# Layer norm of x plus adjacency times dropped-out x

A Trainium2 kernel in raw Bass, and a series of changes to it. Each change is traced through the code, then its result is given.

The host cuts the adjacency into blocks, which sync loads into the three slots of `adj_ring` for twelve full groups of five row tiles and then piece by piece for a tail of three row tiles and one row tile. The tensor engine multiplies 64 tiles of `x_drop` with each group, even tiles into PSUM partitions 0 to 63 and odd tiles into 64 to 127, and counts each used slot or piece in `adj_used`. The vector engine copies the sums to `acc_sb`, the tensor engine turns them back and adds the halves by a matmul with `twofold`, and the vector engine adds `x_nat` and normalises, with the square root on the scalar engine. The last row tile is instead summed with its `x_nat` in the PSUM tensor `final`. Semaphores alone order the engines: loads after the first group's wait on `adj_used`, products on the load semaphores, and the transposing matmuls on `acc_copied`.

## The reference

~~~python
import numpy as np
import jax
import jax.numpy as jnp
def _softmax(x, axis=-1):
    return jax.nn.softmax(x, axis=axis)
def _gelu(x):
    return jax.nn.gelu(x, approximate=True)
def _silu(x):
    return jax.nn.silu(x)
def _sigmoid(x):
    return jax.nn.sigmoid(x)
def _layernorm(x, axis=-1, eps=1e-05):
    m = jnp.mean(x, axis=axis, keepdims=True)
    v = jnp.var(x, axis=axis, keepdims=True)
    return (x - m) / jnp.sqrt(v + eps)
def _scatter_add(tgt, idx, src, axis=0):
    return tgt.at[idx].add(src)
def _segment_sum(src, seg, n):
    return jax.ops.segment_sum(src, seg, n)
kernel_name = 'mk_adj_resnorm_d1_adj_r2_46d33d'
def setup_inputs(seed: int=0):
    np.random.seed(seed)
    _w = jnp.asarray
    def _rec_inputs():
        import jax
        import jax.numpy as jnp
        _gk = jax.random.key(seed)
        x = -0.000929 + 1 * jax.random.normal(jax.random.fold_in(_gk, 1), (8192, 64), jnp.float32)
        _a = jax.random.bernoulli(jax.random.fold_in(_gk, 2), 0.000488281, (8192, 8192))
        _a = jnp.logical_or(_a, jnp.swapaxes(_a, -1, -2))
        _a = jnp.logical_or(_a, jnp.eye(8192, dtype=bool))
        _af = _a.astype(jnp.float32)
        _af = _af * jax.random.uniform(jax.random.fold_in(_gk, 3), (8192, 8192), jnp.float32, 0.05, 1)
        adj = _af
        return (x, adj)
    x, adj = _rec_inputs()
    def _L0_gnn_setup():
        import jax, jax.numpy as jnp
        import numpy as np
        P_DROP = 0.1
        key = jax.random.key(seed)
        k1, k2, k3 = jax.random.split(key, 3)
        N, D = (8192, 64)
        x = jax.random.normal(k1, (N, D), dtype=jnp.float32)
        adj = jax.random.uniform(k2, (N, N), dtype=jnp.float32)
        u = jax.random.uniform(k3, (N, D), dtype=jnp.float32)
        return {'x': x, 'adj': adj, 'u': u}
    _L0_gnn_all = _L0_gnn_setup()
    _L0_gnn_in = {k: v for k, v in _L0_gnn_all.items() if k in ('u',)}
    del _L0_gnn_all
    return {'x': x, 'adj': adj, 'L0_gnn_u': _L0_gnn_in['u']}
def reference(x, adj, L0_gnn_u):
    import jax
    import jax.numpy as jnp
    def _L0_gnn_ref(x, adj, u):
        import jax, jax.numpy as jnp
        import numpy as np
        P_DROP = 0.1
        keep = (u >= P_DROP).astype(x.dtype)
        x_drop = x * keep / (1.0 - P_DROP)
        return jnp.matmul(adj, x_drop)
    x = _layernorm(x + _L0_gnn_ref(x, adj, L0_gnn_u), axis=-1)
    return x
_drawn_inputs = setup_inputs
def setup_inputs(seed=0):
    import zlib
    import numpy as np
    out = dict(_drawn_inputs(seed))
    spreads = {}
    factors = {}
    for name, (base, spread) in spreads.items():
        noise = np.random.default_rng([zlib.crc32(name.encode()), seed]).standard_normal(out[name].shape)
        drawn = base * np.exp(spread * noise) if base else spread * noise
        out[name] = jnp.asarray(drawn.astype(out[name].dtype))
    for name, factor in factors.items():
        out[name] = (out[name] * factor).astype(out[name].dtype)
    return out
~~~

## The kernel

This version passes the check below.

~~~python
import concourse.bass as bass
from concourse import mybir
from contextlib import ExitStack
N = 8192
D = 64
P = 128
KT = N // P
P_DROP = 0.1
EPS = 1e-5
R = 5
FULL = 12
TILE = R * P
SLOT_TILES = [24, 24, 16]
SLOT_FIRST = [sum(SLOT_TILES[:s]) for s in range(len(SLOT_TILES))]
SLOTS = len(SLOT_TILES)
MAIN = FULL * SLOTS
RING = KT * TILE
COLS = TILE // 2
SPLIT = TILE // COLS
TAIL = [(3, [24, 16, 10, 8, 6]), (1, [20, 18, 14, 8, 4])]
LAST = len(TAIL) - 1
FIRST_ROW = [FULL * R + sum(rows for rows, _ in TAIL[:n]) for n in range(len(TAIL))]
FIRST_PIECE = [sum(len(tiles) for _, tiles in TAIL[:n]) for n in range(len(TAIL))]
X_PARTS = 4
PART = KT * D // X_PARTS
PT = KT // X_PARTS
assert FULL * R + sum(rows for rows, _ in TAIL) == KT
assert all(sum(tiles) == KT for _, tiles in TAIL) and sum(SLOT_TILES) == KT
def pieces(n):
    rows, tiles = TAIL[n]
    at = sum(TAIL[m][0] for m in range(n)) * KT * P
    out = []
    for i, count in enumerate(tiles):
        before = sum(tiles[:i])
        out.append((before, count, at + before * rows * P, count * rows * P))
    return out
def build(nc: bass.Bass, xu: bass.AP, adj: bass.AP, out: bass.AP):
    fp32 = mybir.dt.float32
    ALU = mybir.AluOpType
    ACT = mybir.ActivationFunctionType
    out_rows = out.rearrange("(p t) d -> p (t d)", p=P)
    adj_main = adj[0:FULL * P * RING].rearrange("(g c) -> g c", g=FULL)
    def slot_block(s):
        first, width = SLOT_FIRST[s] * TILE * P, SLOT_TILES[s] * TILE * P
        return adj_main[:, first:first + width].rearrange("g (p c) -> g p c", p=P)
    def tail_block(start, width):
        first = (FULL * RING + start) * P
        return adj[first:first + width * P].rearrange("(p c) -> p c", p=P)
    with ExitStack() as ctx:
        def sb(name, shape):
            return ctx.enter_context(nc.sbuf_tensor(name, shape, fp32))
        def sem(name):
            return ctx.enter_context(nc.semaphore(name))
        def ps(name, cols):
            return ctx.enter_context(nc.psum_tensor(name, [P, cols], fp32))
        adj_ring = sb("adj_ring", [P, RING])
        x_and_u = sb("x_and_u", [P, 2 * KT * D])
        x_nat = x_and_u[:, 0:KT * D]
        x_drop = x_and_u[:, KT * D:2 * KT * D]
        normed = x_nat
        identity = sb("identity", [P, P])
        twofold = sb("twofold", [P, D])
        eps = sb("eps", [P, 1])
        acc_sb = sb("acc_sb", [P, TILE])
        summed = sb("summed", [P, R * D])
        stats = sb("stats", [P, R, 6])
        gap = sb("gap", [P, R])
        within = sb("within", [P, R])
        between = sb("between", [P, R])
        squares = sb("squares", [P, R])
        twice_mean = sb("twice_mean", [P, R])
        mean = sb("mean", [P, R])
        std = sb("std", [P, R])
        rstd = sb("rstd", [P, R])
        mean_var = sb("mean_var", [P, 2])
        acc = [ps(f"acc{b}", 512) for b in range(SPLIT)]
        tail_acc = [ps(f"tail_acc{n}", 512) for n in range(len(TAIL))]
        back = ps("back", 512)
        final = ps("final", 512)
        x_loaded = sem("x_loaded")
        chunk_loaded = [sem(f"chunk_loaded{s}") for s in range(SLOTS)]
        piece_loaded = [[sem(f"piece_loaded{n}_{i}") for i in range(len(tiles))]
                        for n, (_, tiles) in enumerate(TAIL)]
        adj_used = sem("adj_used")
        kept_ready = sem("kept_ready")
        drop_ready = sem("drop_ready")
        zeros_ready = sem("zeros_ready")
        identity_ready = sem("identity_ready")
        twofold_ready = sem("twofold_ready")
        acc_copied = sem("acc_copied")
        back_ready = sem("back_ready")
        sum_ready = sem("sum_ready")
        stats_ready = sem("stats_ready")
        gap_ready = sem("gap_ready")
        parts_ready = sem("parts_ready")
        between_ready = sem("between_ready")
        squares_ready = sem("squares_ready")
        eps_ready = sem("eps_ready")
        std_ready = sem("std_ready")
        rstd_ready = sem("rstd_ready")
        normed_ready = sem("normed_ready")
        final_ready = sem("final_ready")
        final_stats = sem("final_stats")
        final_var = sem("final_var")
        out_stored = sem("out_stored")
        block = ctx.enter_context(nc.Block())
        @block.sync
        def _(sp):
            def load(s, group):
                first, width = SLOT_FIRST[s] * TILE, SLOT_TILES[s] * TILE
                sp.dma_start(adj_ring[:, first:first + width], slot_block(s)[group]).then_inc(chunk_loaded[s], 16)
            sp.dma_start(x_and_u[:], xu).then_inc(x_loaded, 16)
            for s in range(SLOTS):
                load(s, 0)
            with sp.Fori(1, FULL) as group:
                for s in range(SLOTS):
                    sp.wait_ge(adj_used, (group - 1) * SLOTS + s + 1)
                    load(s, group)
            for n in range(len(TAIL)):
                for i, (_, _, at, width) in enumerate(pieces(n)):
                    slot = sum(at + width > first * TILE for first in SLOT_FIRST)
                    sp.wait_ge(adj_used, MAIN - SLOTS + slot)
                    sp.dma_start(adj_ring[:, at:at + width], tail_block(at, width)).then_inc(piece_loaded[n][i], 16)
            sp.wait_ge(normed_ready, FULL)
            cols = slice(0, FULL * R * D)
            sp.dma_start(out_rows[:, cols], normed[:, cols]).then_inc(out_stored, 16)
            sp.wait_ge(normed_ready, FULL + LAST)
            cols = slice(FULL * R * D, (KT - 1) * D)
            sp.dma_start(out_rows[:, cols], normed[:, cols]).then_inc(out_stored, 16)
        @block.gpsimd
        def _(pool):
            nc.gpsimd.memset(eps[:], EPS).then_inc(eps_ready, 1)
            nc.gpsimd.memset(identity[:], 0.0).then_inc(zeros_ready, 1)
            pool.wait_ge(zeros_ready, 1)
            nc.gpsimd.affine_select(out=identity[:], in_=identity[:], compare_op=ALU.not_equal, fill=1.0,
                                    base=0, pattern=[[-1, P]], channel_multiplier=1).then_inc(identity_ready, 1)
            pool.wait_ge(identity_ready, 1)
            nc.gpsimd.tensor_tensor(twofold[:], identity[:, 0:D], identity[:, D:P], ALU.add).then_inc(twofold_ready, 1)
        @block.scalar
        def _(act):
            def root(n, rows):
                act.wait_ge(squares_ready, n + 1)
                nc.scalar.activation(std[:, 0:rows], squares[:, 0:rows], ACT.Sqrt, scale=1.0 / D,
                                     bias=eps[:]).then_inc(std_ready, 1)
            act.wait_ge(eps_ready, 1)
            with act.Fori(0, FULL) as g:
                root(g, R)
            for n in range(LAST):
                root(FULL + n, TAIL[n][0])
            act.wait_ge(final_var, 1)
            nc.scalar.activation(std[:, 0:1], mean_var[:, 1:2], ACT.Sqrt, bias=eps[:]).then_inc(std_ready, 1)
            act.wait_ge(normed_ready, FULL + LAST + 1)
            cols = slice((KT - 1) * D, KT * D)
            act.dma_start(out_rows[:, cols], normed[:, cols]).then_inc(out_stored, 16)
            act.wait_ge(out_stored, 16 * 3)
        @block.tensor
        def _(pe):
            def product(into, cols, at, t):
                h = t % 2
                return nc.tensor.matmul(into[h * D:(h + 1) * D, 0:cols], x_drop[:, t * D:(t + 1) * D],
                                        adj_ring[:, at:at + cols], start=(t < 2), stop=(t >= KT - 2))
            def turn_back(rows, done):
                pe.wait_ge(acc_copied, done + 1)
                for r in range(rows):
                    last = nc.tensor.matmul(back[:, r * D:(r + 1) * D], acc_sb[:, r * P:(r + 1) * P], twofold[:],
                                            start=True, stop=True)
                last.then_inc(back_ready, 1)
            pe.wait_ge(twofold_ready, 1)
            with pe.Fori(0, FULL) as g:
                for s in range(SLOTS):
                    pe.wait_ge(chunk_loaded[s], (g + 1) * 16)
                    for pair in range(SLOT_FIRST[s], SLOT_FIRST[s] + SLOT_TILES[s], 2):
                        if pair % PT == 0:
                            pe.wait_ge(drop_ready, pair // PT + 1)
                        for b in range(SPLIT):
                            for t in (pair, pair + 1):
                                last = product(acc[b], COLS, t * TILE + b * COLS, t)
                    last.then_inc(adj_used, 1)
                turn_back(R, g)
            for n, (rows, _) in enumerate(TAIL):
                for i, (before, count, at, _) in enumerate(pieces(n)):
                    pe.wait_ge(piece_loaded[n][i], 16)
                    for t in range(before, before + count):
                        col = at + (t - before) * rows * P
                        last = product(tail_acc[n], rows * P, col, t)
                    last.then_inc(adj_used, 1)
                    if n == LAST and i == 0:
                        turn_back(TAIL[n - 1][0], FULL + n - 1)
                        nc.tensor.matmul(final[:, 0:D], identity[:], x_nat[:, (KT - 1) * D:KT * D],
                                         start=True, stop=False)
            pe.wait_ge(acc_copied, FULL + LAST + 1)
            nc.tensor.matmul(final[:, 0:D], acc_sb[:, 0:P], twofold[:], start=False, stop=True).then_inc(final_ready, 1)
        @block.vector
        def _(dve):
            def take(into, cols, used):
                dve.wait_ge(adj_used, used)
                for b, part in enumerate(into):
                    last = nc.vector.tensor_copy(acc_sb[:, b * cols:(b + 1) * cols], part[:, 0:cols])
                last.then_inc(acc_copied, 1)
            def normalise(n, row, rows):
                dve.wait_ge(back_ready, n + 1)
                nc.vector.tensor_tensor(summed[:, 0:rows * D], back[:, 0:rows * D], x_nat[:, bass.ds(row * D, rows * D)],
                                        ALU.add).then_inc(sum_ready, 1)
                dve.wait_ge(sum_ready, n + 1)
                for r in range(rows):
                    last = nc.vector.bn_stats(stats[:, r, :], summed[:, r * D:(r + 1) * D])
                last.then_inc(stats_ready, 1)
                m0, q0, m1, q1 = (stats[:, 0:rows, i] for i in (1, 2, 4, 5))
                dve.wait_ge(stats_ready, n + 1)
                nc.vector.tensor_tensor(gap[:, 0:rows], m0, m1, ALU.subtract).then_inc(gap_ready, 1)
                nc.vector.tensor_tensor(within[:, 0:rows], q0, q1, ALU.add)
                nc.vector.tensor_tensor(twice_mean[:, 0:rows], m0, m1, ALU.add).then_inc(parts_ready, 1)
                dve.wait_ge(gap_ready, n + 1)
                nc.vector.scalar_tensor_tensor(out=between[:, 0:rows], in0=gap[:, 0:rows], scalar=D / 4,
                                               in1=gap[:, 0:rows], op0=ALU.mult, op1=ALU.mult
                                               ).then_inc(between_ready, 1)
                dve.wait_ge(parts_ready, n + 1)
                nc.vector.tensor_scalar(mean[:, 0:rows], twice_mean[:, 0:rows], 0.5, None, ALU.mult)
                dve.wait_ge(between_ready, n + 1)
                nc.vector.tensor_tensor(squares[:, 0:rows], within[:, 0:rows], between[:, 0:rows],
                                        ALU.add).then_inc(squares_ready, 1)
                dve.wait_ge(std_ready, n + 1)
                nc.vector.reciprocal(rstd[:, 0:rows], std[:, 0:rows]).then_inc(rstd_ready, 1)
                dve.wait_ge(rstd_ready, n + 1)
                for r in range(rows):
                    last = nc.vector.tensor_scalar(normed[:, bass.ds((row + r) * D, D)], summed[:, r * D:(r + 1) * D],
                                                   mean[:, r:r + 1], rstd[:, r:r + 1],
                                                   ALU.subtract, ALU.mult)
                last.then_inc(normed_ready, 1)
                dve.wait_ge(normed_ready, n + 1)
            dve.wait_ge(x_loaded, 16)
            for i in range(X_PARTS):
                cols = slice(i * PART, (i + 1) * PART)
                nc.vector.scalar_tensor_tensor(out=x_drop[:, cols], in0=x_drop[:, cols], scalar=P_DROP,
                                               in1=x_nat[:, cols], op0=ALU.is_ge, op1=ALU.mult
                                               ).then_inc(kept_ready, 1)
                dve.wait_ge(kept_ready, i + 1)
                nc.vector.tensor_scalar(x_drop[:, cols], x_drop[:, cols], 1.0 / (1.0 - P_DROP), None,
                                        ALU.mult).then_inc(drop_ready, 1)
            with dve.Fori(0, FULL) as g:
                take(acc, COLS, (g + 1) * SLOTS)
                normalise(g, g * R, R)
            for n in range(LAST):
                rows = TAIL[n][0]
                take([tail_acc[n]], rows * P, MAIN + FIRST_PIECE[n] + len(TAIL[n][1]))
                normalise(FULL + n, FIRST_ROW[n], rows)
            take([tail_acc[LAST]], P, MAIN + FIRST_PIECE[LAST] + len(TAIL[LAST][1]))
            dve.wait_ge(final_ready, 1)
            nc.vector.bn_stats(stats[:, 0, :], final[:, 0:D]).then_inc(final_stats, 1)
            dve.wait_ge(final_stats, 1)
            nc.vector.bn_aggr(mean_var[:], stats[:, 0, :]).then_inc(final_var, 1)
            dve.wait_ge(std_ready, FULL + LAST + 1)
            nc.vector.reciprocal(rstd[:, 0:1], std[:, 0:1]).then_inc(rstd_ready, 1)
            dve.wait_ge(rstd_ready, FULL + LAST + 1)
            nc.vector.tensor_scalar(normed[:, (KT - 1) * D:KT * D], final[:, 0:D], mean_var[:, 0:1], rstd[:, 0:1],
                                    ALU.subtract, ALU.mult).then_inc(normed_ready, 1)
def kernel(x, adj, L0_gnn_u):
    import numpy as np
    import concourse.bacc as bacc
    from concourse.bass_utils import run_bass_kernel_spmd
    x, adj, u = np.asarray(x), np.asarray(adj), np.asarray(L0_gnn_u)
    by_row = adj.reshape(P, KT, P, KT).transpose(1, 3, 2, 0)
    blocks = np.empty(N * N, adj.dtype)
    def put(first, row, rows, before, count):
        part = by_row[row:row + rows, before:before + count].transpose(2, 1, 0, 3)
        blocks[first:first + part.size].reshape(part.shape)[...] = part
    for g in range(FULL):
        for s, (before, count) in enumerate(zip(SLOT_FIRST, SLOT_TILES)):
            put((g * RING + before * TILE) * P, g * R, R, before, count)
    for n, (rows, _) in enumerate(TAIL):
        for before, count, at, _ in pieces(n):
            put((FULL * RING + at) * P, FIRST_ROW[n], rows, before, count)
    x_and_u = np.concatenate([x.reshape(P, KT * D), u.reshape(P, KT * D)], axis=1)
    arrays = {"xu": x_and_u, "adj_blocks": blocks}
    nc = bacc.Bacc("TRN2", target_bir_lowering=False, num_devices=1)
    args = [nc.dram_tensor(name, a.shape, mybir.dt.from_np(a.dtype), kind="ExternalInput").ap()
            for name, a in arrays.items()]
    out = nc.dram_tensor("out", (N, D), mybir.dt.float32, kind="ExternalOutput").ap()
    build(nc, *args, out)
    r = run_bass_kernel_spmd(nc, [arrays], core_ids=[0])
    return r.results[0]["out"]
~~~

## The check

Each version is built for the chip and then run in the instruction-level simulator with its race detector on. The run must end, and the outputs must be finite and agree with the reference within bounds. A version can fail by a data race (a PSUM bank conflict among them), a semaphore race, a deadlock, NaN or inf, wrong values, a read of memory that it has not written, or a refusal by the build. The simulator fills memory that was never written with NaN and refuses most reads of bytes that still belong to an earlier tile.

## Change 1, to the kernel above

~~~diff
--- before.py
+++ after.py
@@ -7,15 +7,18 @@
 KT = N // P
 P_DROP = 0.1
 EPS = 1e-5
-R = 5
-FULL = 12
+R = 4
+FULL = 15
 TILE = R * P
 SLOT_TILES = [24, 24, 16]
 SLOT_FIRST = [sum(SLOT_TILES[:s]) for s in range(len(SLOT_TILES))]
 SLOTS = len(SLOT_TILES)
+LAST_TILES = [24, 20, 12, 8]
+LAST_FIRST = [sum(LAST_TILES[:i]) for i in range(len(LAST_TILES))]
+WAITS = sorted(set(SLOT_FIRST + LAST_FIRST))
 MAIN = FULL * SLOTS
 RING = KT * TILE
-COLS = TILE // 2
+COLS = TILE
 SPLIT = TILE // COLS
 TAIL = [(3, [24, 16, 10, 8, 6]), (1, [20, 18, 14, 8, 4])]
 LAST = len(TAIL) - 1
@@ -25,7 +28,7 @@
 PART = KT * D // X_PARTS
 PT = KT // X_PARTS
 assert FULL * R + sum(rows for rows, _ in TAIL) == KT
-assert all(sum(tiles) == KT for _, tiles in TAIL) and sum(SLOT_TILES) == KT
+assert all(sum(tiles) == KT for _, tiles in TAIL) and sum(SLOT_TILES) == sum(LAST_TILES) == KT
 def pieces(n):
     rows, tiles = TAIL[n]
     at = sum(TAIL[m][0] for m in range(n)) * KT * P
@@ -39,12 +42,12 @@
     ALU = mybir.AluOpType
     ACT = mybir.ActivationFunctionType
     out_rows = out.rearrange("(p t) d -> p (t d)", p=P)
-    adj_main = adj[0:FULL * P * RING].rearrange("(g c) -> g c", g=FULL)
+    adj_main = adj[0:(FULL - 1) * P * RING].rearrange("(g c) -> g c", g=FULL - 1)
     def slot_block(s):
         first, width = SLOT_FIRST[s] * TILE * P, SLOT_TILES[s] * TILE * P
         return adj_main[:, first:first + width].rearrange("g (p c) -> g p c", p=P)
-    def tail_block(start, width):
-        first = (FULL * RING + start) * P
+    def block_of(group, start, width):
+        first = (group * RING + start) * P
         return adj[first:first + width * P].rearrange("(p c) -> p c", p=P)
     with ExitStack() as ctx:
         def sb(name, shape):
@@ -60,6 +63,7 @@
         normed = x_nat
         identity = sb("identity", [P, P])
         twofold = sb("twofold", [P, D])
+        told = sb("told", [P, 1])
         eps = sb("eps", [P, 1])
         acc_sb = sb("acc_sb", [P, TILE])
         summed = sb("summed", [P, R * D])
@@ -79,6 +83,8 @@
         final = ps("final", 512)
         x_loaded = sem("x_loaded")
         chunk_loaded = [sem(f"chunk_loaded{s}") for s in range(SLOTS)]
+        last_loaded = [sem(f"last_loaded{i}") for i in range(len(LAST_TILES))]
+        tiles_ready = sem("tiles_ready")
         piece_loaded = [[sem(f"piece_loaded{n}_{i}") for i in range(len(tiles))]
                         for n, (_, tiles) in enumerate(TAIL)]
         adj_used = sem("adj_used")
@@ -112,15 +118,20 @@
             sp.dma_start(x_and_u[:], xu).then_inc(x_loaded, 16)
             for s in range(SLOTS):
                 load(s, 0)
-            with sp.Fori(1, FULL) as group:
+            with sp.Fori(1, FULL - 1) as group:
                 for s in range(SLOTS):
                     sp.wait_ge(adj_used, (group - 1) * SLOTS + s + 1)
                     load(s, group)
+            for i, (before, count) in enumerate(zip(LAST_FIRST, LAST_TILES)):
+                at, width = before * TILE, count * TILE
+                slot = sum(at + width > first * TILE for first in SLOT_FIRST)
+                sp.wait_ge(adj_used, MAIN - 2 * SLOTS + slot)
+                sp.dma_start(adj_ring[:, at:at + width], block_of(FULL - 1, at, width)).then_inc(last_loaded[i], 16)
             for n in range(len(TAIL)):
                 for i, (_, _, at, width) in enumerate(pieces(n)):
                     slot = sum(at + width > first * TILE for first in SLOT_FIRST)
                     sp.wait_ge(adj_used, MAIN - SLOTS + slot)
-                    sp.dma_start(adj_ring[:, at:at + width], tail_block(at, width)).then_inc(piece_loaded[n][i], 16)
+                    sp.dma_start(adj_ring[:, at:at + width], block_of(FULL, at, width)).then_inc(piece_loaded[n][i], 16)
             sp.wait_ge(normed_ready, FULL)
             cols = slice(0, FULL * R * D)
             sp.dma_start(out_rows[:, cols], normed[:, cols]).then_inc(out_stored, 16)
@@ -142,9 +153,25 @@
                 act.wait_ge(squares_ready, n + 1)
                 nc.scalar.activation(std[:, 0:rows], squares[:, 0:rows], ACT.Sqrt, scale=1.0 / D,
                                      bias=eps[:]).then_inc(std_ready, 1)
+            def tell(before, count):
+                stretches = sum(before <= first < before + count for first in WAITS)
+                nc.scalar.activation(told[:], eps[:], ACT.Copy).then_inc(tiles_ready, stretches)
             act.wait_ge(eps_ready, 1)
-            with act.Fori(0, FULL) as g:
-                root(g, R)
+            for s in range(SLOTS):
+                act.wait_ge(chunk_loaded[s], 16)
+                tell(SLOT_FIRST[s], SLOT_TILES[s])
+            with act.Fori(1, FULL - 1) as g:
+                for s in range(SLOTS):
+                    act.wait_ge(chunk_loaded[s], (g + 1) * 16)
+                    tell(SLOT_FIRST[s], SLOT_TILES[s])
+                    if s == 0:
+                        root(g - 1, R)
+            for i in range(len(LAST_TILES)):
+                act.wait_ge(last_loaded[i], 16)
+                tell(LAST_FIRST[i], LAST_TILES[i])
+                if i == 0:
+                    root(FULL - 2, R)
+            root(FULL - 1, R)
             for n in range(LAST):
                 root(FULL + n, TAIL[n][0])
             act.wait_ge(final_var, 1)
@@ -168,8 +195,9 @@
             pe.wait_ge(twofold_ready, 1)
             with pe.Fori(0, FULL) as g:
                 for s in range(SLOTS):
-                    pe.wait_ge(chunk_loaded[s], (g + 1) * 16)
                     for pair in range(SLOT_FIRST[s], SLOT_FIRST[s] + SLOT_TILES[s], 2):
+                        if pair in WAITS:
+                            pe.wait_ge(tiles_ready, g * len(WAITS) + WAITS.index(pair) + 1)
                         if pair % PT == 0:
                             pe.wait_ge(drop_ready, pair // PT + 1)
                         for b in range(SPLIT):
@@ -265,7 +293,9 @@
         part = by_row[row:row + rows, before:before + count].transpose(2, 1, 0, 3)
         blocks[first:first + part.size].reshape(part.shape)[...] = part
     for g in range(FULL):
-        for s, (before, count) in enumerate(zip(SLOT_FIRST, SLOT_TILES)):
+        tiles = SLOT_TILES if g < FULL - 1 else LAST_TILES
+        for i, count in enumerate(tiles):
+            before = sum(tiles[:i])
             put((g * RING + before * TILE) * P, g * R, R, before, count)
     for n, (rows, _) in enumerate(TAIL):
         for before, count, at, _ in pieces(n):
~~~

The change moves to four-row groups with one 512-column accumulator, loads the last full group in four `LAST_TILES` pieces, and has the scalar engine announce landed tiles to the tensor engine through `tiles_ready`. Two things are to be checked: whether successive writes of `told` by `tell` are ordered against each other, and whether each `tiles_ready` count the tensor engine awaits implies that its stretch of `adj_ring` has landed.

The three calls of `tell` ahead of the loop each issue `nc.scalar.activation(told[:], eps[:], ACT.Copy)` onto one [128, 1] buffer. Between the first and the second stands only `act.wait_ge(chunk_loaded[s], 16)` with s = 1. That semaphore is filled by `load(1, 0)`, which sync issues without awaiting anything. The first activation increments only `tiles_ready`, and the scalar engine never waits on it. The second write of `told` therefore has no semaphore edge back to the first. Writes of `std` in `root` differ: each follows a `squares_ready` count that the vector engine raises after using the previous `std`.

`WAITS` is [0, 24, 44, 48, 56]. The slots add 1, 2 and 2, the last pieces 1, 1, 2 and 1, so every group adds 5 and each awaited count comes after its stretch's DMA wait. This place holds.

What decides is `told`: two unordered writes at the second `tell` of group 0, a data race. A chip would not be harmed, since nothing reads `told` and every write copies the same `eps`.

Verdict: it fails with a data race.

Result: the version failed with a data race.

~~~text
RaceCondition: Single-core race (core 0)
WRITE(told) without proper synchronization with prior op WRITE(told) which is Activation instruction #1, but this WRITE is only synchronized with Activation instructions through #0.
Prior Instruction I-137 : ACT Activation wait:S[chunk_loaded0]>=16 out=[dt.float32@told_set:[[1, 128], [1, 1]]] in=[dt.float32@eps_set:[[1, 128], [1, 1]], 0, 1, 0] func=ActivationFunctionType.Copy  update:S[tiles_ready]++1
Current Instruction I-139 : ACT Activation out=[dt.float32@told_set:[[1, 128], [1, 1]]] in=[dt.float32@eps_set:[[1, 128], [1, 1]], 0, 1, 0] func=ActivationFunctionType.Copy  update:S[tiles_ready]+=2
~~~

## Change 2, to the kernel above

~~~diff
--- before.py
+++ after.py
@@ -21,6 +21,8 @@
 LAST = len(TAIL) - 1
 FIRST_ROW = [FULL * R + sum(rows for rows, _ in TAIL[:n]) for n in range(len(TAIL))]
 FIRST_PIECE = [sum(len(tiles) for _, tiles in TAIL[:n]) for n in range(len(TAIL))]
+DIRECT = 2
+HALVED = KT - sum(TAIL[LAST][1][-DIRECT:])
 X_PARTS = 4
 PART = KT * D // X_PARTS
 PT = KT // X_PARTS
@@ -99,7 +101,6 @@
         std_ready = sem("std_ready")
         rstd_ready = sem("rstd_ready")
         normed_ready = sem("normed_ready")
-        final_ready = sem("final_ready")
         final_stats = sem("final_stats")
         final_var = sem("final_var")
         out_stored = sem("out_stored")
@@ -155,10 +156,10 @@
             act.wait_ge(out_stored, 16 * 3)
         @block.tensor
         def _(pe):
-            def product(into, cols, at, t):
+            def product(into, cols, at, t, end):
                 h = t % 2
                 return nc.tensor.matmul(into[h * D:(h + 1) * D, 0:cols], x_drop[:, t * D:(t + 1) * D],
-                                        adj_ring[:, at:at + cols], start=(t < 2), stop=(t >= KT - 2))
+                                        adj_ring[:, at:at + cols], start=(t < 2), stop=(t >= end - 2))
             def turn_back(rows, done):
                 pe.wait_ge(acc_copied, done + 1)
                 for r in range(rows):
@@ -174,7 +175,7 @@
                             pe.wait_ge(drop_ready, pair // PT + 1)
                         for b in range(SPLIT):
                             for t in (pair, pair + 1):
-                                last = product(acc[b], COLS, t * TILE + b * COLS, t)
+                                last = product(acc[b], COLS, t * TILE + b * COLS, t, KT)
                     last.then_inc(adj_used, 1)
                 turn_back(R, g)
             for n, (rows, _) in enumerate(TAIL):
@@ -182,14 +183,19 @@
                     pe.wait_ge(piece_loaded[n][i], 16)
                     for t in range(before, before + count):
                         col = at + (t - before) * rows * P
-                        last = product(tail_acc[n], rows * P, col, t)
+                        if n < LAST or t < HALVED:
+                            last = product(tail_acc[n], rows * P, col, t, KT if n < LAST else HALVED)
+                        else:
+                            last = nc.tensor.matmul(final[:, 0:D], adj_ring[:, col:col + P],
+                                                    x_drop[:, t * D:(t + 1) * D], start=False, stop=(t == KT - 1))
                     last.then_inc(adj_used, 1)
                     if n == LAST and i == 0:
                         turn_back(TAIL[n - 1][0], FULL + n - 1)
                         nc.tensor.matmul(final[:, 0:D], identity[:], x_nat[:, (KT - 1) * D:KT * D],
                                          start=True, stop=False)
-            pe.wait_ge(acc_copied, FULL + LAST + 1)
-            nc.tensor.matmul(final[:, 0:D], acc_sb[:, 0:P], twofold[:], start=False, stop=True).then_inc(final_ready, 1)
+                    if n == LAST and i == len(TAIL[n][1]) - 2:
+                        pe.wait_ge(acc_copied, FULL + LAST + 1)
+                        nc.tensor.matmul(final[:, 0:D], acc_sb[:, 0:P], twofold[:], start=False, stop=False)
         @block.vector
         def _(dve):
             def take(into, cols, used):
@@ -244,8 +250,8 @@
                 rows = TAIL[n][0]
                 take([tail_acc[n]], rows * P, MAIN + FIRST_PIECE[n] + len(TAIL[n][1]))
                 normalise(FULL + n, FIRST_ROW[n], rows)
-            take([tail_acc[LAST]], P, MAIN + FIRST_PIECE[LAST] + len(TAIL[LAST][1]))
-            dve.wait_ge(final_ready, 1)
+            take([tail_acc[LAST]], P, MAIN + FIRST_PIECE[LAST] + len(TAIL[LAST][1]) - DIRECT)
+            dve.wait_ge(adj_used, MAIN + FIRST_PIECE[LAST] + len(TAIL[LAST][1]))
             nc.vector.bn_stats(stats[:, 0, :], final[:, 0:D]).then_inc(final_stats, 1)
             dve.wait_ge(final_stats, 1)
             nc.vector.bn_aggr(mean_var[:], stats[:, 0, :]).then_inc(final_var, 1)
~~~

The change sends the products of the last two tail pieces straight into `final`, with `adj_ring` as stationary operand, and folds `acc_sb` in between them. Two things are to be checked: whether every matmul into `final` adds onto the group that the `identity` matmul opens, and whether `take` of `tail_acc[LAST]` waits for all products below `HALVED` without awaiting one that itself waits on `acc_copied`.

`final` is a 512-column PSUM tensor, one bank of its own. The `identity` matmul after piece 0 of the last tail block carries `start=True` and writes 128 partitions by 64 columns. The products of tiles 52 to 59, the `acc_sb` matmul and the products of tiles 60 to 63 follow in program order, all with `start=False` on these same partitions and columns. By the Trainium skill (PSUM — Partial Sum Buffer) a matmul without the start flag adds where the written bit is set, and among plain fp32 matmuls, the only kind here, only a start flag in that bank clears it. No other start touches this bank, so all of them add.

`HALVED` is 64 - 12 = 52, the end of piece 2. `adj_used` is then 36 + 5 + 3 = 44, which is what `take` awaits: 36 + 5 + 5 - 2. The tensor engine waits for `acc_copied` 14 only after piece 3, with `adj_used` at 45, so the copy can already run and supplies 14. The vector engine reads `final` at 46, the increment of the last product, behind every matmul into `final`.

Verdict: it passes the check.

Result: the version passed the check.

## Change 3, to the kernel above

~~~diff
--- before.py
+++ after.py
@@ -7,15 +7,18 @@
 KT = N // P
 P_DROP = 0.1
 EPS = 1e-5
-R = 5
-FULL = 12
+R = 4
+FULL = 15
 TILE = R * P
 SLOT_TILES = [24, 24, 16]
 SLOT_FIRST = [sum(SLOT_TILES[:s]) for s in range(len(SLOT_TILES))]
 SLOTS = len(SLOT_TILES)
+LAST_TILES = [24, 20, 12, 8]
+LAST_FIRST = [sum(LAST_TILES[:i]) for i in range(len(LAST_TILES))]
+WAITS = sorted(set(SLOT_FIRST + LAST_FIRST))
 MAIN = FULL * SLOTS
 RING = KT * TILE
-COLS = TILE // 2
+COLS = TILE
 SPLIT = TILE // COLS
 TAIL = [(3, [24, 16, 10, 8, 6]), (1, [20, 18, 14, 8, 4])]
 LAST = len(TAIL) - 1
@@ -25,7 +28,7 @@
 PART = KT * D // X_PARTS
 PT = KT // X_PARTS
 assert FULL * R + sum(rows for rows, _ in TAIL) == KT
-assert all(sum(tiles) == KT for _, tiles in TAIL) and sum(SLOT_TILES) == KT
+assert all(sum(tiles) == KT for _, tiles in TAIL) and sum(SLOT_TILES) == sum(LAST_TILES) == KT
 def pieces(n):
     rows, tiles = TAIL[n]
     at = sum(TAIL[m][0] for m in range(n)) * KT * P
@@ -39,12 +42,12 @@
     ALU = mybir.AluOpType
     ACT = mybir.ActivationFunctionType
     out_rows = out.rearrange("(p t) d -> p (t d)", p=P)
-    adj_main = adj[0:FULL * P * RING].rearrange("(g c) -> g c", g=FULL)
+    adj_main = adj[0:(FULL - 1) * P * RING].rearrange("(g c) -> g c", g=FULL - 1)
     def slot_block(s):
         first, width = SLOT_FIRST[s] * TILE * P, SLOT_TILES[s] * TILE * P
         return adj_main[:, first:first + width].rearrange("g (p c) -> g p c", p=P)
-    def tail_block(start, width):
-        first = (FULL * RING + start) * P
+    def block_of(group, start, width):
+        first = (group * RING + start) * P
         return adj[first:first + width * P].rearrange("(p c) -> p c", p=P)
     with ExitStack() as ctx:
         def sb(name, shape):
@@ -60,6 +63,7 @@
         normed = x_nat
         identity = sb("identity", [P, P])
         twofold = sb("twofold", [P, D])
+        told = sb("told", [P, 1])
         eps = sb("eps", [P, 1])
         acc_sb = sb("acc_sb", [P, TILE])
         summed = sb("summed", [P, R * D])
@@ -79,6 +83,8 @@
         final = ps("final", 512)
         x_loaded = sem("x_loaded")
         chunk_loaded = [sem(f"chunk_loaded{s}") for s in range(SLOTS)]
+        last_loaded = [sem(f"last_loaded{i}") for i in range(len(LAST_TILES))]
+        tiles_ready = sem("tiles_ready")
         piece_loaded = [[sem(f"piece_loaded{n}_{i}") for i in range(len(tiles))]
                         for n, (_, tiles) in enumerate(TAIL)]
         adj_used = sem("adj_used")
@@ -112,15 +118,20 @@
             sp.dma_start(x_and_u[:], xu).then_inc(x_loaded, 16)
             for s in range(SLOTS):
                 load(s, 0)
-            with sp.Fori(1, FULL) as group:
+            with sp.Fori(1, FULL - 1) as group:
                 for s in range(SLOTS):
                     sp.wait_ge(adj_used, (group - 1) * SLOTS + s + 1)
                     load(s, group)
+            for i, (before, count) in enumerate(zip(LAST_FIRST, LAST_TILES)):
+                at, width = before * TILE, count * TILE
+                slot = sum(at + width > first * TILE for first in SLOT_FIRST)
+                sp.wait_ge(adj_used, MAIN - 2 * SLOTS + slot)
+                sp.dma_start(adj_ring[:, at:at + width], block_of(FULL - 1, at, width)).then_inc(last_loaded[i], 16)
             for n in range(len(TAIL)):
                 for i, (_, _, at, width) in enumerate(pieces(n)):
                     slot = sum(at + width > first * TILE for first in SLOT_FIRST)
                     sp.wait_ge(adj_used, MAIN - SLOTS + slot)
-                    sp.dma_start(adj_ring[:, at:at + width], tail_block(at, width)).then_inc(piece_loaded[n][i], 16)
+                    sp.dma_start(adj_ring[:, at:at + width], block_of(FULL, at, width)).then_inc(piece_loaded[n][i], 16)
             sp.wait_ge(normed_ready, FULL)
             cols = slice(0, FULL * R * D)
             sp.dma_start(out_rows[:, cols], normed[:, cols]).then_inc(out_stored, 16)
@@ -136,6 +147,16 @@
                                     base=0, pattern=[[-1, P]], channel_multiplier=1).then_inc(identity_ready, 1)
             pool.wait_ge(identity_ready, 1)
             nc.gpsimd.tensor_tensor(twofold[:], identity[:, 0:D], identity[:, D:P], ALU.add).then_inc(twofold_ready, 1)
+            def tell(before, count):
+                stretches = sum(before <= first < before + count for first in WAITS)
+                nc.gpsimd.memset(told[:], 0.0).then_inc(tiles_ready, stretches)
+            with pool.Fori(0, FULL - 1) as g:
+                for s in range(SLOTS):
+                    pool.wait_ge(chunk_loaded[s], (g + 1) * 16)
+                    tell(SLOT_FIRST[s], SLOT_TILES[s])
+            for i in range(len(LAST_TILES)):
+                pool.wait_ge(last_loaded[i], 16)
+                tell(LAST_FIRST[i], LAST_TILES[i])
         @block.scalar
         def _(act):
             def root(n, rows):
@@ -168,8 +189,9 @@
             pe.wait_ge(twofold_ready, 1)
             with pe.Fori(0, FULL) as g:
                 for s in range(SLOTS):
-                    pe.wait_ge(chunk_loaded[s], (g + 1) * 16)
                     for pair in range(SLOT_FIRST[s], SLOT_FIRST[s] + SLOT_TILES[s], 2):
+                        if pair in WAITS:
+                            pe.wait_ge(tiles_ready, g * len(WAITS) + WAITS.index(pair) + 1)
                         if pair % PT == 0:
                             pe.wait_ge(drop_ready, pair // PT + 1)
                         for b in range(SPLIT):
@@ -265,7 +287,9 @@
         part = by_row[row:row + rows, before:before + count].transpose(2, 1, 0, 3)
         blocks[first:first + part.size].reshape(part.shape)[...] = part
     for g in range(FULL):
-        for s, (before, count) in enumerate(zip(SLOT_FIRST, SLOT_TILES)):
+        tiles = SLOT_TILES if g < FULL - 1 else LAST_TILES
+        for i, count in enumerate(tiles):
+            before = sum(tiles[:i])
             put((g * RING + before * TILE) * P, g * R, R, before, count)
     for n, (rows, _) in enumerate(TAIL):
         for before, count, at, _ in pieces(n):
~~~

The change moves to four-row groups with one 512-column accumulator, loads the last full group in `LAST_TILES` pieces, and has gpsimd announce landed tiles through memsets that increment `tiles_ready`. Two things are to be checked: whether the increments from `tell` add up to the `WAITS` counts the tensor engine awaits in every group, and whether successive memsets of `told` are ordered against each other.

`WAITS` holds 0, 24, 44, 48 and 56, and `tell` adds the number of entries inside its stretch. The slots of 24, 24 and 16 tiles add 1, 2 and 2; the `LAST_TILES` pieces add 1, 1, 2 and 1. Both sums are 5, so `tiles_ready` is 5 × (g + 1) after group g, and fourteen trips plus the last pieces give the 75 that the tensor engine awaits at its end. The counts match in every group.

Every `tell` issues `nc.gpsimd.memset(told[:], 0.0)` on one buffer. In the first trip of `pool.Fori(0, FULL - 1)` the second memset is separated from the first only by the wait for `chunk_loaded[1]`, and sync issues `load(1, 0)` without awaiting gpsimd. The last completion of its own that gpsimd has awaited is `identity_ready`, ahead of every memset of `told`. No gpsimd line waits on `tiles_ready`.

The second memset is thus not ordered behind the first, a data race on `told`. A chip would not be harmed: every memset stores zero and nothing reads `told`.

Verdict: it fails with a data race.

Result: the version failed with a data race.

~~~text
RaceCondition: Single-core race (core 0)
WRITE(told) without proper synchronization with prior op WRITE(told) which is Pool instruction #10, but this WRITE is only synchronized with Pool instructions through #8.
Prior Instruction I-143 :  PL Memset wait:S[chunk_loaded0]>=R[Pool_tmp_140] out=[dt.float32@told_set:[[1, 128], [1, 1]]] mode=Const constant=0  update:S[tiles_ready]++1
Current Instruction I-145 :  PL Memset out=[dt.float32@told_set:[[1, 128], [1, 1]]] mode=Const constant=0  update:S[tiles_ready]+=2
~~~

## Change 4, to the kernel above

~~~diff
--- before.py
+++ after.py
@@ -13,6 +13,9 @@
 SLOT_TILES = [24, 24, 16]
 SLOT_FIRST = [sum(SLOT_TILES[:s]) for s in range(len(SLOT_TILES))]
 SLOTS = len(SLOT_TILES)
+LAST_TILES = [24, 20, 12, 8]
+LAST_FIRST = [sum(LAST_TILES[:i]) for i in range(len(LAST_TILES))]
+WAITS = sorted(set(SLOT_FIRST + LAST_FIRST))
 MAIN = FULL * SLOTS
 RING = KT * TILE
 COLS = TILE // 2
@@ -25,7 +28,7 @@
 PART = KT * D // X_PARTS
 PT = KT // X_PARTS
 assert FULL * R + sum(rows for rows, _ in TAIL) == KT
-assert all(sum(tiles) == KT for _, tiles in TAIL) and sum(SLOT_TILES) == KT
+assert all(sum(tiles) == KT for _, tiles in TAIL) and sum(SLOT_TILES) == sum(LAST_TILES) == KT
 def pieces(n):
     rows, tiles = TAIL[n]
     at = sum(TAIL[m][0] for m in range(n)) * KT * P
@@ -39,12 +42,12 @@
     ALU = mybir.AluOpType
     ACT = mybir.ActivationFunctionType
     out_rows = out.rearrange("(p t) d -> p (t d)", p=P)
-    adj_main = adj[0:FULL * P * RING].rearrange("(g c) -> g c", g=FULL)
+    adj_main = adj[0:(FULL - 1) * P * RING].rearrange("(g c) -> g c", g=FULL - 1)
     def slot_block(s):
         first, width = SLOT_FIRST[s] * TILE * P, SLOT_TILES[s] * TILE * P
         return adj_main[:, first:first + width].rearrange("g (p c) -> g p c", p=P)
-    def tail_block(start, width):
-        first = (FULL * RING + start) * P
+    def block_of(group, start, width):
+        first = (group * RING + start) * P
         return adj[first:first + width * P].rearrange("(p c) -> p c", p=P)
     with ExitStack() as ctx:
         def sb(name, shape):
@@ -60,6 +63,7 @@
         normed = x_nat
         identity = sb("identity", [P, P])
         twofold = sb("twofold", [P, D])
+        told = sb("told", [P, 1])
         eps = sb("eps", [P, 1])
         acc_sb = sb("acc_sb", [P, TILE])
         summed = sb("summed", [P, R * D])
@@ -79,6 +83,8 @@
         final = ps("final", 512)
         x_loaded = sem("x_loaded")
         chunk_loaded = [sem(f"chunk_loaded{s}") for s in range(SLOTS)]
+        last_loaded = [sem(f"last_loaded{i}") for i in range(len(LAST_TILES))]
+        tiles_ready = sem("tiles_ready")
         piece_loaded = [[sem(f"piece_loaded{n}_{i}") for i in range(len(tiles))]
                         for n, (_, tiles) in enumerate(TAIL)]
         adj_used = sem("adj_used")
@@ -112,15 +118,20 @@
             sp.dma_start(x_and_u[:], xu).then_inc(x_loaded, 16)
             for s in range(SLOTS):
                 load(s, 0)
-            with sp.Fori(1, FULL) as group:
+            with sp.Fori(1, FULL - 1) as group:
                 for s in range(SLOTS):
                     sp.wait_ge(adj_used, (group - 1) * SLOTS + s + 1)
                     load(s, group)
+            for i, (before, count) in enumerate(zip(LAST_FIRST, LAST_TILES)):
+                at, width = before * TILE, count * TILE
+                slot = sum(at + width > first * TILE for first in SLOT_FIRST)
+                sp.wait_ge(adj_used, MAIN - 2 * SLOTS + slot)
+                sp.dma_start(adj_ring[:, at:at + width], block_of(FULL - 1, at, width)).then_inc(last_loaded[i], 16)
             for n in range(len(TAIL)):
                 for i, (_, _, at, width) in enumerate(pieces(n)):
                     slot = sum(at + width > first * TILE for first in SLOT_FIRST)
                     sp.wait_ge(adj_used, MAIN - SLOTS + slot)
-                    sp.dma_start(adj_ring[:, at:at + width], tail_block(at, width)).then_inc(piece_loaded[n][i], 16)
+                    sp.dma_start(adj_ring[:, at:at + width], block_of(FULL, at, width)).then_inc(piece_loaded[n][i], 16)
             sp.wait_ge(normed_ready, FULL)
             cols = slice(0, FULL * R * D)
             sp.dma_start(out_rows[:, cols], normed[:, cols]).then_inc(out_stored, 16)
@@ -142,9 +153,25 @@
                 act.wait_ge(squares_ready, n + 1)
                 nc.scalar.activation(std[:, 0:rows], squares[:, 0:rows], ACT.Sqrt, scale=1.0 / D,
                                      bias=eps[:]).then_inc(std_ready, 1)
+            def tell(before, count):
+                stretches = sum(before <= first < before + count for first in WAITS)
+                act.sem_inc(tiles_ready, stretches)
             act.wait_ge(eps_ready, 1)
-            with act.Fori(0, FULL) as g:
-                root(g, R)
+            for s in range(SLOTS):
+                act.wait_ge(chunk_loaded[s], 16)
+                tell(SLOT_FIRST[s], SLOT_TILES[s])
+            with act.Fori(1, FULL - 1) as g:
+                for s in range(SLOTS):
+                    act.wait_ge(chunk_loaded[s], (g + 1) * 16)
+                    tell(SLOT_FIRST[s], SLOT_TILES[s])
+                    if s == 0:
+                        root(g - 1, R)
+            for i in range(len(LAST_TILES)):
+                act.wait_ge(last_loaded[i], 16)
+                tell(LAST_FIRST[i], LAST_TILES[i])
+                if i == 0:
+                    root(FULL - 2, R)
+            root(FULL - 1, R)
             for n in range(LAST):
                 root(FULL + n, TAIL[n][0])
             act.wait_ge(final_var, 1)
@@ -168,8 +195,9 @@
             pe.wait_ge(twofold_ready, 1)
             with pe.Fori(0, FULL) as g:
                 for s in range(SLOTS):
-                    pe.wait_ge(chunk_loaded[s], (g + 1) * 16)
                     for pair in range(SLOT_FIRST[s], SLOT_FIRST[s] + SLOT_TILES[s], 2):
+                        if pair in WAITS:
+                            pe.wait_ge(tiles_ready, g * len(WAITS) + WAITS.index(pair) + 1)
                         if pair % PT == 0:
                             pe.wait_ge(drop_ready, pair // PT + 1)
                         for b in range(SPLIT):
@@ -265,7 +293,9 @@
         part = by_row[row:row + rows, before:before + count].transpose(2, 1, 0, 3)
         blocks[first:first + part.size].reshape(part.shape)[...] = part
     for g in range(FULL):
-        for s, (before, count) in enumerate(zip(SLOT_FIRST, SLOT_TILES)):
+        tiles = SLOT_TILES if g < FULL - 1 else LAST_TILES
+        for i, count in enumerate(tiles):
+            before = sum(tiles[:i])
             put((g * RING + before * TILE) * P, g * R, R, before, count)
     for n, (rows, _) in enumerate(TAIL):
         for before, count, at, _ in pieces(n):
~~~

The change loads the last full group in four `LAST_TILES` pieces and has the scalar engine pass landed tiles to the tensor engine by `act.sem_inc` on `tiles_ready`. Two things are to be checked: whether `act.sem_inc` takes effect only after the preceding DMA wait has passed, and whether the interleaving of `tell` and `root` lets the scalar, tensor and vector engines all advance.

In every `tell`, `act.sem_inc` comes directly after a wait for the full count of `chunk_loaded[s]` or `last_loaded[i]`. The Trainium skill (PSUM — Partial Sum Buffer) says that semaphore operations run on the sequencer and do not await the completion of earlier engine instructions. Here the increment announces a DMA that this sequencer has just awaited, and no activation's result. Slots add 1, 2, 2 and last pieces 1, 1, 2, 1, so each of the five `WAITS` counts follows the landing of its stretch.

In trip g the scalar engine first awaits slot 0 of group g, loaded once slot 0 of group g - 1 is used. That needs `turn_back` of group g - 2, hence, of the square roots, none after `root` of group g - 3, issued two trips earlier.

`root(g - 1, R)` needs the products of group g - 1, all announced, and `root` of group g - 2, issued one trip earlier. `turn_back(R, g - 1)` precedes group g on the tensor engine, so the unannounced slots of group g block nothing. The last pieces await `adj_used` 31, 32, 33 and 33, all given by group 10. Every engine advances.

Verdict: it passes the check.

Result: the version passed the check.

## Change 5, on top of change 4

~~~diff
--- before.py
+++ after.py
@@ -7,8 +7,8 @@
 KT = N // P
 P_DROP = 0.1
 EPS = 1e-5
-R = 5
-FULL = 12
+R = 4
+FULL = 15
 TILE = R * P
 SLOT_TILES = [24, 24, 16]
 SLOT_FIRST = [sum(SLOT_TILES[:s]) for s in range(len(SLOT_TILES))]
@@ -18,7 +18,7 @@
 WAITS = sorted(set(SLOT_FIRST + LAST_FIRST))
 MAIN = FULL * SLOTS
 RING = KT * TILE
-COLS = TILE // 2
+COLS = TILE
 SPLIT = TILE // COLS
 TAIL = [(3, [24, 16, 10, 8, 6]), (1, [20, 18, 14, 8, 4])]
 LAST = len(TAIL) - 1
@@ -153,22 +153,27 @@
                 act.wait_ge(squares_ready, n + 1)
                 nc.scalar.activation(std[:, 0:rows], squares[:, 0:rows], ACT.Sqrt, scale=1.0 / D,
                                      bias=eps[:]).then_inc(std_ready, 1)
-            def tell(before, count):
+            def tell(group, before, count):
+                told_before = sum(first < before for first in WAITS)
                 stretches = sum(before <= first < before + count for first in WAITS)
-                act.sem_inc(tiles_ready, stretches)
+                if before:
+                    act.wait_ge(tiles_ready, group * len(WAITS) + told_before)
+                elif not (isinstance(group, int) and group == 0):
+                    act.wait_ge(tiles_ready, group * len(WAITS))
+                nc.scalar.activation(told[:], eps[:], ACT.Copy).then_inc(tiles_ready, stretches)
             act.wait_ge(eps_ready, 1)
             for s in range(SLOTS):
                 act.wait_ge(chunk_loaded[s], 16)
-                tell(SLOT_FIRST[s], SLOT_TILES[s])
+                tell(0, SLOT_FIRST[s], SLOT_TILES[s])
             with act.Fori(1, FULL - 1) as g:
                 for s in range(SLOTS):
                     act.wait_ge(chunk_loaded[s], (g + 1) * 16)
-                    tell(SLOT_FIRST[s], SLOT_TILES[s])
+                    tell(g, SLOT_FIRST[s], SLOT_TILES[s])
                     if s == 0:
                         root(g - 1, R)
             for i in range(len(LAST_TILES)):
                 act.wait_ge(last_loaded[i], 16)
-                tell(LAST_FIRST[i], LAST_TILES[i])
+                tell(FULL - 1, LAST_FIRST[i], LAST_TILES[i])
                 if i == 0:
                     root(FULL - 2, R)
             root(FULL - 1, R)
~~~

The change moves to four-row groups with one 512-column accumulator and replaces `act.sem_inc` by an activation into `told` that first waits on `tiles_ready`. Two things are to be checked: whether the count that `tell` awaits equals exactly the increments of all earlier tells, and whether the 512-column product into `acc` stays within one PSUM bank.

`tiles_ready` is incremented only by `tell`. With `WAITS` at [0, 24, 44, 48, 56] the slots add 1, 2 and 2, and `told_before` is 1 at tile 24 and 3 at tile 48. The last pieces add 1, 1, 2 and 1, and `told_before` is 1, 2 and 4 at tiles 24, 44 and 56. A call at tile 0 awaits `group * len(WAITS)`, five per finished group and 70 for the last; only the very first call, which has no predecessor, awaits nothing. The awaited count is always the whole sum so far, so it is reached only when every earlier activation into `told` has completed. Writes of `told` are ordered, and those activations need nothing later, so the wait ends.

`COLS` equals `TILE`, 512, and `SPLIT` is 1. A product row is 512 × 4 = 2,048 bytes, exactly the 2 KiB bank. Even tiles write partitions 0 to 63 and odd tiles 64 to 127, so the starts at t = 0 and t = 1 clear different quadrants. `turn_back` awaits the copy of all 512 columns before the next group's products overwrite `acc`.

Verdict: it passes the check.

Result: the version passed the check.

## Change 6, on top of change 2

~~~diff
--- before.py
+++ after.py
@@ -17,7 +17,7 @@
 RING = KT * TILE
 COLS = TILE // 2
 SPLIT = TILE // COLS
-TAIL = [(3, [24, 16, 10, 8, 6]), (1, [20, 18, 14, 8, 4])]
+TAIL = [(3, [26, 15, 11, 8, 4]), (1, [13, 16, 12, 8, 6, 4, 2, 2, 1])]
 LAST = len(TAIL) - 1
 FIRST_ROW = [FULL * R + sum(rows for rows, _ in TAIL[:n]) for n in range(len(TAIL))]
 FIRST_PIECE = [sum(len(tiles) for _, tiles in TAIL[:n]) for n in range(len(TAIL))]
@@ -104,32 +104,16 @@
         final_stats = sem("final_stats")
         final_var = sem("final_var")
         out_stored = sem("out_stored")
+        last_stored = sem("last_stored")
         block = ctx.enter_context(nc.Block())
-        @block.sync
-        def _(sp):
+        @block.gpsimd
+        def _(pool):
             def load(s, group):
                 first, width = SLOT_FIRST[s] * TILE, SLOT_TILES[s] * TILE
-                sp.dma_start(adj_ring[:, first:first + width], slot_block(s)[group]).then_inc(chunk_loaded[s], 16)
-            sp.dma_start(x_and_u[:], xu).then_inc(x_loaded, 16)
+                pool.dma_start(adj_ring[:, first:first + width], slot_block(s)[group]).then_inc(chunk_loaded[s], 16)
+            pool.dma_start(x_and_u[:], xu).then_inc(x_loaded, 16)
             for s in range(SLOTS):
                 load(s, 0)
-            with sp.Fori(1, FULL) as group:
-                for s in range(SLOTS):
-                    sp.wait_ge(adj_used, (group - 1) * SLOTS + s + 1)
-                    load(s, group)
-            for n in range(len(TAIL)):
-                for i, (_, _, at, width) in enumerate(pieces(n)):
-                    slot = sum(at + width > first * TILE for first in SLOT_FIRST)
-                    sp.wait_ge(adj_used, MAIN - SLOTS + slot)
-                    sp.dma_start(adj_ring[:, at:at + width], tail_block(at, width)).then_inc(piece_loaded[n][i], 16)
-            sp.wait_ge(normed_ready, FULL)
-            cols = slice(0, FULL * R * D)
-            sp.dma_start(out_rows[:, cols], normed[:, cols]).then_inc(out_stored, 16)
-            sp.wait_ge(normed_ready, FULL + LAST)
-            cols = slice(FULL * R * D, (KT - 1) * D)
-            sp.dma_start(out_rows[:, cols], normed[:, cols]).then_inc(out_stored, 16)
-        @block.gpsimd
-        def _(pool):
             nc.gpsimd.memset(eps[:], EPS).then_inc(eps_ready, 1)
             nc.gpsimd.memset(identity[:], 0.0).then_inc(zeros_ready, 1)
             pool.wait_ge(zeros_ready, 1)
@@ -137,6 +121,21 @@
                                     base=0, pattern=[[-1, P]], channel_multiplier=1).then_inc(identity_ready, 1)
             pool.wait_ge(identity_ready, 1)
             nc.gpsimd.tensor_tensor(twofold[:], identity[:, 0:D], identity[:, D:P], ALU.add).then_inc(twofold_ready, 1)
+            with pool.Fori(1, FULL) as group:
+                for s in range(SLOTS):
+                    pool.wait_ge(adj_used, (group - 1) * SLOTS + s + 1)
+                    load(s, group)
+            for n in range(len(TAIL)):
+                for i, (_, _, at, width) in enumerate(pieces(n)):
+                    slot = sum(at + width > first * TILE for first in SLOT_FIRST)
+                    pool.wait_ge(adj_used, MAIN - SLOTS + slot)
+                    pool.dma_start(adj_ring[:, at:at + width], tail_block(at, width)).then_inc(piece_loaded[n][i], 16)
+            pool.wait_ge(normed_ready, FULL)
+            cols = slice(0, FULL * R * D)
+            pool.dma_start(out_rows[:, cols], normed[:, cols]).then_inc(out_stored, 16)
+            pool.wait_ge(normed_ready, FULL + LAST)
+            cols = slice(FULL * R * D, (KT - 1) * D)
+            pool.dma_start(out_rows[:, cols], normed[:, cols]).then_inc(out_stored, 16)
         @block.scalar
         def _(act):
             def root(n, rows):
@@ -152,8 +151,9 @@
             nc.scalar.activation(std[:, 0:1], mean_var[:, 1:2], ACT.Sqrt, bias=eps[:]).then_inc(std_ready, 1)
             act.wait_ge(normed_ready, FULL + LAST + 1)
             cols = slice((KT - 1) * D, KT * D)
-            act.dma_start(out_rows[:, cols], normed[:, cols]).then_inc(out_stored, 16)
-            act.wait_ge(out_stored, 16 * 3)
+            act.dma_start(out_rows[:, cols], normed[:, cols]).then_inc(last_stored, 16)
+            act.wait_ge(out_stored, 16 * 2)
+            act.wait_ge(last_stored, 16)
         @block.tensor
         def _(pe):
             def product(into, cols, at, t, end):
~~~

The change issues the loads and first two stores from gpsimd, recuts the tail pieces, and gives the scalar engine's final store its own semaphore `last_stored`. Two things are to be checked: whether the split point `HALVED`, now 61, leaves every tail tile summed exactly once, and whether the closing waits on `out_stored` and `last_stored` cover all three stores with each semaphore fed from one queue.

The pieces of the last block begin at tiles 0, 13, 29, 41, 49, 55, 59, 61 and 63, and `HALVED` is 64 - 3 = 61, a piece boundary. Tiles 0 to 60 go by parity into `tail_acc[LAST]`, 31 into the lower half and 30 into the upper, and `twofold` adds the halves. Tiles 61 to 63 go into `final`. `take` awaits 36 + 5 + 9 - 2 = 48, the count after tile 60. The tensor engine waits for `acc_copied` 14 one piece later, at 49, so the copy is already released. Each tile is summed once.

gpsimd stores row tiles 0 to 59 after `normed_ready` 12 and 60 to 62 after 13, each adding 16 to `out_stored`. The scalar queue stores row tile 63 after 14, adding 16 to `last_stored`. The closing waits of 32 and 16 equal the full sums, so neither passes while a store that it counts is in flight, and each semaphore has one issuing queue.

gpsimd also raises `eps_ready` and `twofold_ready` before its first wait on `adj_used`, so the moved loads hold up no engine that they depend on.

Verdict: it passes the check.

Result: the version passed the check.

## Change 7, on top of change 4

~~~diff
--- before.py
+++ after.py
@@ -63,7 +63,6 @@
         normed = x_nat
         identity = sb("identity", [P, P])
         twofold = sb("twofold", [P, D])
-        told = sb("told", [P, 1])
         eps = sb("eps", [P, 1])
         acc_sb = sb("acc_sb", [P, TILE])
         summed = sb("summed", [P, R * D])
@@ -195,9 +194,8 @@
             pe.wait_ge(twofold_ready, 1)
             with pe.Fori(0, FULL) as g:
                 for s in range(SLOTS):
+                    pe.wait_ge(chunk_loaded[s], (g + 1) * 16)
                     for pair in range(SLOT_FIRST[s], SLOT_FIRST[s] + SLOT_TILES[s], 2):
-                        if pair in WAITS:
-                            pe.wait_ge(tiles_ready, g * len(WAITS) + WAITS.index(pair) + 1)
                         if pair % PT == 0:
                             pe.wait_ge(drop_ready, pair // PT + 1)
                         for b in range(SPLIT):
@@ -293,9 +291,7 @@
         part = by_row[row:row + rows, before:before + count].transpose(2, 1, 0, 3)
         blocks[first:first + part.size].reshape(part.shape)[...] = part
     for g in range(FULL):
-        tiles = SLOT_TILES if g < FULL - 1 else LAST_TILES
-        for i, count in enumerate(tiles):
-            before = sum(tiles[:i])
+        for s, (before, count) in enumerate(zip(SLOT_FIRST, SLOT_TILES)):
             put((g * RING + before * TILE) * P, g * R, R, before, count)
     for n, (rows, _) in enumerate(TAIL):
         for before, count, at, _ in pieces(n):
~~~

The change drops `told`, makes the tensor engine wait on `chunk_loaded` rather than `tiles_ready`, and has the host lay out every full group by `SLOT_TILES`. Two things are to be checked: whether the host layout of the last full group matches the `LAST_TILES` pieces that sync loads, and whether `chunk_loaded` reaches the count awaited in every iteration of the tensor engine's loop.

The host now writes group 11 in blocks of 24, 24 and 16 tiles, while sync still reads it through `block_of(FULL - 1, at, width)` in pieces of 24, 20, 12 and 8. Each block is partition-major over its own width: a partition's share is 24 × 640 elements in the host's second block but 20 × 640 in sync's second piece. From tile 24 on, most of group 11 would be misplaced in `adj_ring`. That fault appears only when outputs are compared.

`chunk_loaded[0]` gets 16 from `load(0, 0)` and 16 from each of the ten trips of `sp.Fori(1, FULL - 1)`, 176 in all. The tensor engine's loop reaches g = 11 and awaits 12 × 16 = 192. The last group's DMAs increment `last_loaded`, so nothing more arrives.

The tensor engine stops with `adj_used` at 33. Sync has issued the four last pieces, but its first tail piece awaits 36 - 3 + 1 = 34. The vector engine awaits 36 in `take`, and the scalar engine awaits `squares_ready` 12 behind it. All of them depend on the stopped tensor engine, so the deadlock comes before any value can be compared.

Verdict: it deadlocks.

Result: the version deadlocked.

~~~text
DeadlockException: Deadlock detected!
simulate(): machine quiescent with 10 timeline(s) still parked — deadlock:
  The program has branches, so an instruction said to be still to come may never run.
  Core 0: PE is stuck at I-193 (EventSemaphore, just before kernel.py:186): chunk_loaded0 (Sem101) is 176 and must be >= 192. Everything found on this core that adds to it has run; SP I-72 (DMACopy, kernel.py:116) is the last in program order.
  Core 0: SP is stuck at I-100 (DMACopy, kernel.py:133): adj_used (Sem119) is 33 and must be >= 34. PE I-242 (Matmult, kernel.py:186) adds 1 on each pass of its loop, and PE is stuck in that loop at I-193; 12 more instructions would add to it.
[cut]
~~~
